# A change to a kernel

A Trainium2 kernel in raw Bass. Each change is traced through the code before it is run; then its result is given, and at the end why.

## The inputs

From the reference program:

~~~python
kernel_name = 'mk_seq_preln_d1_jaxref_r8_dc0886'
_drawn_inputs = setup_inputs
def setup_inputs(seed: int=0):
    np.random.seed(seed)
    _w = jnp.asarray
    def _L0_attn_setup():
        import jax, jax.numpy as jnp
        import numpy as np
        B, L, D = (2, 256, 128)
        H, HD = (16, 64)
        LD = 32
        key = jax.random.key(seed)
        ks = jax.random.split(key, 6)
        s = lambda fan_in: 1.0 / np.sqrt(fan_in)
        x_bld = jax.random.normal(ks[0], (B, L, D), dtype=jnp.float32)
        Wq = jax.random.normal(ks[1], (D, H, HD), dtype=jnp.float32) * s(D)
        Wkv_down = jax.random.normal(ks[2], (D, LD), dtype=jnp.float32) * s(D)
        Wk_up = jax.random.normal(ks[3], (LD, H, HD), dtype=jnp.float32) * s(LD)
        Wv_up = jax.random.normal(ks[4], (LD, H, HD), dtype=jnp.float32) * s(LD)
        Wout = jax.random.normal(ks[5], (H, HD, D), dtype=jnp.float32) * s(H * HD)
        return {'x_bld': x_bld, 'Wq': Wq, 'Wkv_down': Wkv_down, 'Wk_up': Wk_up, 'Wv_up': Wv_up, 'Wout': Wout}
    _L0_attn_in = _L0_attn_setup()
    def _L0_ffn_setup():
        import jax, jax.numpy as jnp
        import numpy as np
        TEMPERATURE = 0.5
        CAPACITY_FACTOR = 1.25
        TOP_K = 1
        key = jax.random.key(seed)
        ks = jax.random.split(key, 5)
        B, S, D, H, E = (4, 256, 128, 256, 8)
        s = 0.02
        return {'x': jax.random.normal(ks[0], (B, S, D), jnp.float32), 'gate_w': jax.random.normal(ks[1], (E, D), jnp.float32) * s, 'gate_b': jnp.zeros((E,), jnp.float32), 'rms_w': jnp.ones((E,), jnp.float32), 'w1': jax.random.normal(ks[2], (E, D, H), jnp.float32) * s, 'b1': jnp.zeros((E, H), jnp.float32), 'w2': jax.random.normal(ks[3], (E, H, D), jnp.float32) * s, 'b2': jnp.zeros((E, D), jnp.float32)}
    _L0_ffn_in = _L0_ffn_setup()
    _d = {'L0_attn_x_bld': _L0_attn_in['x_bld'], 'L0_attn_Wq': _L0_attn_in['Wq'], 'L0_attn_Wkv_down': _L0_attn_in['Wkv_down'], 'L0_attn_Wk_up': _L0_attn_in['Wk_up'], 'L0_attn_Wv_up': _L0_attn_in['Wv_up'], 'L0_attn_Wout': _L0_attn_in['Wout'], 'L0_ffn_gate_w': _L0_ffn_in['gate_w'], 'L0_ffn_gate_b': _L0_ffn_in['gate_b'], 'L0_ffn_rms_w': _L0_ffn_in['rms_w'], 'L0_ffn_w1': _L0_ffn_in['w1'], 'L0_ffn_b1': _L0_ffn_in['b1'], 'L0_ffn_w2': _L0_ffn_in['w2'], 'L0_ffn_b2': _L0_ffn_in['b2']}
    _x0 = _d['L0_attn_x_bld']
    _d['L0_attn_x_bld'] = jax.random.normal(jax.random.fold_in(jax.random.key(seed), 1), (32, 256, 128), dtype=_x0.dtype)
    del _x0
    return _d
def setup_inputs(seed=0):
    import zlib
    import numpy as np
    out = dict(_drawn_inputs(seed))
    spreads = {'L0_ffn_gate_b': (0.0, 0.1),
     'L0_ffn_rms_w': (1.0, 0.2),
     'L0_ffn_b1': (0.0, 0.1),
     'L0_ffn_b2': (0.0, 0.1)}
    factors = {}
    for name, (base, spread) in spreads.items():
        noise = np.random.default_rng([zlib.crc32(name.encode()), seed]).standard_normal(out[name].shape)
        drawn = base * np.exp(spread * noise) if base else spread * noise
        out[name] = jnp.asarray(drawn.astype(out[name].dtype))
    for name, factor in factors.items():
        out[name] = (out[name] * factor).astype(out[name].dtype)
    return out
~~~

## The kernel

This version passes the check below. Parts that the changes do not touch are left out, as marked.

~~~python
import concourse.bass as bass
from concourse import mybir
from contextlib import ExitStack
def preln_block(nc, x, Wq, Wkv, Wk_up, Wv_up, Wout, gate_w, gate_b, rms_w, w1, b1, w2, b2, out):
    F32, F32R, BF16 = mybir.dt.float32, mybir.dt.float32r, mybir.dt.bfloat16
    ALU, ACT, AX = mybir.AluOpType, mybir.ActivationFunctionType, mybir.AxisListType
    B, L, D = x.shape
    _, H, HD = Wq.shape
    C = Wkv.shape[1]
    E, _, FH = w1.shape
    P = 128
    G = P // C
    NG = H // G
    QT = L // P
    NT = B * QT
    NBUF = 3
    PR = 6
    HC = E * FH // P
    CH = 512
    CT = CH // P
    NC = NT // CT
# ... lines 22 to 29 left out
    out_tiles = out.rearrange("b (s p) d -> p (b s) d", p=P)
    keep = ExitStack()
    with keep:
        def sem(name):
            return keep.enter_context(nc.semaphore(name))
        def sb(name, shape, dt=F32):
            return keep.enter_context(nc.sbuf_tensor(name, shape, dt))
        X = sb("X", [P, NT, D])
# ... lines 38 to 41 left out
        ident = sb("ident", [P, P])
        w_raw = sb("w_raw", [P, 512])
        banks = [keep.enter_context(nc.psum_tensor(f"bank{i}", [P, 512], F32)) for i in range(2)]
        SA = keep.enter_context(nc.psum_tensor("scores_q", [P, 3, 512], F32))
        SB_ = keep.enter_context(nc.psum_tensor("scores_k", [P, 3, 512], F32))
# ... lines 47 to 64 left out
        wk_sb = Pr[1][0:C, 0:H * HD]
        wv_sb = Pr[2][0:C, 0:H * HD]
        wo_sb = Pr[3][:, 0:H * HD].rearrange("p (g o) -> p g o", o=D)
        wqT = Pr[4][:, 0:H * HD].rearrange("p (g d) -> p g d", d=D)
        wkT = Pr[5][:, 0:H * C].rearrange("p (g s c) -> p g s c", s=2, c=C)
        wvT = Pr[5][:, H * C:H * C + H // 2 * C].rearrange("p (g c) -> p g c", c=C)
# ... lines 71 to 74 left out
        Wvo = sb("Wvo", [P, NG, D], F32)
# ... lines 76 to 82 left out
        wq_in, wk_in, wv_in, wo_in = [sem(f"wq_in{i}") for i in range(2)], sem("wk_in"), sem("wv_in"), sem("wo_in")
        lat_in, ffn_in = sem("lat_in"), sem("ffn_in")
        consts, zeroed = sem("consts"), sem("zeroed")
        ones_set, selects_begun = sem("ones_set"), sem("selects_begun")
        k_zeroed, kT_ready, qT_ready, vT_ready = sem("k_zeroed"), sem("kT_ready"), sem("qT_ready"), sem("vT_ready")
        kT_copied, qT_copied, v_copied = sem("kT_copied"), sem("qT_copied"), sem("v_copied")
        A_ready, A_copied, vo_ready, vo_copied = sem("A_ready"), sem("A_copied"), sem("vo_ready"), sem("vo_copied")
        var_ready, rstd_done = sem("var_ready"), sem("rstd_done")
# ... lines 91 to 95 left out
        q_ready, q_hi_done, q_lo_done = sem("q_ready"), sem("q_hi_done"), sem("q_lo_done")
# ... lines 97 to 121 left out
        NH, RU, LAG = 4, 4, 2
# ... lines 123 to 133 left out
        h_hi = [columns(Qs[2], k) for k in range(NH)]
        h_lo = [columns(Qs[2], NH + k) for k in range(NH)]
        hid = [Pr[2][:, CH * k:CH * k + CH] for k in range(NH)]
        y = [Pr[3][:, CH * u:CH * u + CH].rearrange("p (j d) -> p j d", d=D) for u in range(2)]
        b1_rows = sb("b1_rows", [HC, P], F32)
        b1_col = sb("b1_col", [P, HC], F32)
# ... lines 140 to 145 left out
        zero_col, gelu_of_zero = sb("zero_col", [P, 1]), sb("gelu_of_zero", [P, 1])
        b2_col = sb("b2_col", [D, 1], F32)
# ... lines 148 to 151 left out
        xn2 = xx[:, :, :].rearrange("p a (s d) -> p (a s) d", d=D)
        yT = On[:, 0:2, :].rearrange("p a q -> p (a q)")
        lg = sb("lg", [P, CT, E], F32)
        lg2 = sb("lg2", [P, CT, E], F32)
        ms = sb("ms", [P, CT], F32)
        rms = sb("rms", [P, CT], F32)
        z = sb("z", [P, CT, E], F32)
        ez = sb("ez", [P, CT, E], F32)
        zmax = sb("zmax", [P, CT], F32)
        g = sb("g", [P, CT], F32)
        norm = [sb(f"norm{u}", [P, CT], F32) for u in range(2)]
        def bank_x(c):
            return SB_[:, 0, :] if after(c, 1) else banks[0][:, :]
        bank_y = SB_[:, 1, :]
        up_banks = [SB_[:, 2, :], SA[:, 0, :], SA[:, 1, :], SA[:, 2, :]]
        sum_banks = [banks[1], banks[0]]
        b1_in, gw_in, b2_in = sem("b1_in"), sem("gw_in"), sem("b2_in")
        small_ready, gwh_done, small_done, w_hi_done, w_lo_done = [sem(n_) for n_ in
            ("small_ready", "gwh_done", "small_done", "w_hi_done", "w_lo_done")]
        st2 = sb("st2", [P, CT, 6], F32)
        st2_done, aggrs_begun = sem("st2_done"), sem("aggrs_begun")
        fv = sem("fv")
        var_done, rstd2_done, xn2_done, xT2_ready, xhi_done, xlo_done = [sem(n_) for n_ in
            ("var_done", "rstd2_done", "xn2_done", "xT2_ready", "xhi_done", "xlo_done")]
        lg_ready, ms_done, rms_done, z_done, ez_done, norm_done = [sem(n_) for n_ in
            ("lg_ready", "ms_done", "rms_done", "z_done", "ez_done", "norm_done")]
        up_ready, hhi_done, hid_done, hlo_done, down_done = [sem(n_) for n_ in
            ("up_ready", "hhi_done", "hid_done", "hlo_done", "down_done")]
        gate_step, bias_added, yT_done, yT_turned, y_done = [sem(n_) for n_ in ("gate_step", "bias_added", "yT_done", "yT_turned", "y_done")]
        stored = [sem(f"stored{u}") for u in range(2)]
# ... lines 182 to 189 left out
        def after(c, k):
            return not isinstance(c, int) or c >= k
        with nc.Block() as block:
            @block.sync
            def _(sp):
                half = H * HD // 2
                sp.dma_start(wk_sb, Wk_up.rearrange("c h k -> c (h k)")).then_inc(wk_in, 16)
                sp.dma_start(X[:, 0:FIRST, :], x_tiles[:, 0:FIRST, :]).then_inc(x_in[0], 16)
                for n in range(2):
                    sp.dma_start(wq_sb[:, half * n:half * n + half],
                                 Wq.rearrange("d h k -> d (h k)")[:, half * n:half * n + half]).then_inc(wq_in[n], 16)
                def load_x(n):
                    sp.dma_start(X[:, FIRST * n:FIRST * n + FIRST, :], x_tiles[:, FIRST * n:FIRST * n + FIRST, :]).then_inc(x_in[n], 16)
                load_x(1)
                sp.dma_start(wv_sb, Wv_up.rearrange("c h k -> c (h k)")).then_inc(wv_in, 16)
                sp.dma_start(wo_sb, Wout.rearrange("(g a) k o -> (a k) g o", a=2)).then_inc(wo_in, 16)
                for n in range(2, HEAD):
                    load_x(n)
                def load_w(n):
                    if n:
                        sp.wait_ge(w_lo_done, n)
# ... lines 211 to 217 left out
                def load_small():
                    sp.dma_start(gw[:, :], gate_w).then_inc(gw_in, 16)
                    sp.dma_start(gate_rows[:, 0, :], gate_b.rearrange("(o e) -> o e", o=1)).then_inc(gw_in, 16)
                    sp.dma_start(gate_rows[:, 1, :], rms_w.rearrange("(o e) -> o e", o=1)).then_inc(gw_in, 16)
                    sp.dma_start(b2_rows[:, :], b2).then_inc(b2_in, 16)
                    sp.dma_start(b1_rows[:, :], b1.rearrange("e (a p) -> (e a) p", p=P)).then_inc(b1_in, 16)
                def stack_q(b, r, u):
                    sp.wait_ge(q_hi_done, 2 * b + 2)
                    for k, src in ((0, q_hi), (2, q_hi)):
                        for t in range(NG):
                            sp.dma_start(Qs[u][k * C:(k + 1) * C, G * t:G * t + G, :].bitcast(F32),
                                         src[t * C:(t + 1) * C, :, :].bitcast(F32)).then_inc(q_stacked[u][t], 16)
                def spread_sums(b):
                    sp.wait_ge(rden_done, b + 1)
                    if b == B - 1:
                        sp.wait_ge(on_done, b)
# ... lines 234 to 237 left out
                def stack_first(b):
                    hi, lo = queries_of(b)
                    for t in range(NG):
                        for k, src, done in ((0, hi, q_hi_done), (2, hi, q_hi_done), (1, lo, q_lo_done)):
                            sp.wait_ge(done, 2 * b + 2)
                            sp.dma_start(Qs[b][k * C:(k + 1) * C, G * t:G * t + G, :].bitcast(F32),
                                         src[t * C:(t + 1) * C, :, :].bitcast(F32)).then_inc(q_stacked[b][t], 16)
# ... lines 245 to 247 left out
                def step(i, r, u, ahead):
# ... lines 249 to 254 left out
                    elif i // 2 == 8:
                        load_small()
                    if ahead >= 2:
                        stack_q(i + 2, *turn(r, u, 2))
# ... lines 259 to 269 stand in the diff
                pool.memset(mask[:, :], 0.0).then_inc(zeroed, 1)
                pool.memset(one_t[:, :, :], 0.0).then_inc(zeroed, 1)
                pool.memset(neg_half[:, :], -0.5).then_inc(zeroed, 1)
                pool.memset(zero_col[:, :], 0.0).then_inc(zeroed, 1)
                pool.memset(ones[:, :], 1.0).then_inc(zeroed, 1)
                pool.memset(euler[:, :], 2.718281828459045).then_inc(zeroed, 1)
                pool.wait_ge(zeroed, 7)
                pool.affine_select(out=ident[:, :], in_=ident[:, :], compare_op=ALU.not_equal, fill=1.0, base=0,
                                   pattern=[[-1, P]], channel_multiplier=1).then_inc(consts, 1)
                def root(first, n, ready):
                    pool.wait_ge(var_ready, ready)
                    pool.tensor_tensor(rstd[:, first:first + n], std[:, first:first + n], neg_half[:, 0:n],
                                       ALU.pow).then_inc(rstd_done, 1)
# ... lines 283 to 289 left out
                pool.affine_select(out=one_t[:, :, :].rearrange("p t (w n) -> p t w n", n=2 * NG),
                                   in_=one_t[:, :, :].rearrange("p t (w n) -> p t w n", n=2 * NG),
                                   compare_op=ALU.not_equal, fill=1.0, base=0,
                                   pattern=[[-1, 2 * NG], [0, C // (2 * NG)], [1, 2 * NG]], channel_multiplier=0).then_inc(consts, 1)
# ... lines 294 to 309 left out
                def sum_probs(b, t, u):
                    blocks = Pr[(NG * u + t) % PR][:, :].rearrange("p (n q) -> p n q", q=P)
                    pool.wait_ge(masked, NG * b + t + 1)
                    pool.tensor_tensor(blocks[:, 3 * G:4 * G, :], blocks[:, 1:2 * G:2, :], blocks[:, 2 * G:3 * G, :],
                                       ALU.add).then_inc(summed, 1)
                def divide(b):
# ... lines 316 to 319 left out
                    pool.tensor_tensor(On[:, :, :], O_of(b)[:, :, :], rdb[:, :, :], ALU.mult).then_inc(on_done, 1)
                def rsqrt_var(c, u):
                    pool.wait_ge(var_done, c + 1)
                    pool.tensor_tensor(rstd2[u][:, :], var_eps[:, :], neg_half[:, 0:CT], ALU.pow).then_inc(rstd2_done, 1)
# ... lines 324 to 326 left out
                def gate_root(c):
                    pool.wait_ge(ms_done, c + 1)
                    pool.tensor_tensor(rms[:, :], ms[:, :], neg_half[:, 0:CT], ALU.pow).then_inc(rms_done, 1)
# ... lines 330 to 337 left out
                def step(i, r, u, ahead):
# ... lines 339 to 360 left out
                    if i and AHEAD - 1 + i < B:
# ... lines 362 to 364 left out
                divide(B - 1)
                def chunk_step(c, r, u, more):
                    if more:
                        rsqrt_var(c + 1, 1 - u)
                        gates(c + 1)
                chunks(pool, chunk_step)
# ... lines 371 to 378 stand in the diff
                    ins = act.activation(wkT[half, :, s, :], SB_[half, 2, 0:H // 2 * C].rearrange("p (g c) -> p g c", c=C), ACT.Copy)
                ins.then_inc(kT_copied, 1)
                for n in range(2):
                    act.wait_ge(qT_ready, n + 1)
                    act.activation(wqT[:, 4 * n:4 * n + 4, :], SB_[:, n, :].rearrange("p (g d) -> p g d", d=D),
# ... lines 384 to 390 stand in the diff
                                   scale=float(HD) ** -0.5).then_inc(A_copied, 1)
# ... lines 392 to 398 stand in the diff
                    act.activation(xT_hi[:, :], banks[0][:, 0:L], ACT.Copy)
                    act.activation(xnT[:, :], banks[0][:, 0:L], ACT.Copy).then_inc(xT_copied, 1)
                def high_latents(b, u):
                    act.wait_ge(lat_ready, b + 1)
                    act.activation(Ls[u][0:KS, :], banks[0][0:KS, 0:L], ACT.Copy)
                    act.activation(Ln[u][:, :, :].rearrange("p s c -> p (s c)"), banks[0][:, L:L + QT * C],
                                   ACT.Copy).then_inc(lat_hi_done, 1)
                def high_queries(b, before):
# ... lines 407 to 409 left out
                    for k in range(2):
                        act.wait_ge(q_ready, 2 * b + k + 1)
                        act.activation(columns(queries_of(b)[0], k), banks[1 - k][:, :], ACT.Copy).then_inc(q_hi_done, 1)
# ... lines 413 to 417 left out
                def stack_low(b, u, some):
                    act.wait_ge(q_lo_done, 2 * b + 2)
                    for t in some:
                        act.dma_start(Qs[u][C:2 * C, G * t:G * t + G, :].bitcast(F32),
                                      q_lo[t * C:t * C + C, :, :].bitcast(F32)).then_inc(q_stacked[u][t], 16)
                def copy_o(b, t):
                    act.wait_ge(o_ready, NG * b + t + 1)
                    if 1 <= b < B - 1:
                        act.wait_ge(on_done, b)
                    act.activation(O_of(b)[:, t, :], banks[int(t != 1)][:, 0:L], ACT.Copy).then_inc(o_copied, 1)
                def exps(b, t, u):
# ... lines 429 to 432 left out
                        act.wait_ge(d_ready, b - 1)
                    bank = score_banks(b, t)
                    act.activation(Pr[(NG * u + t) % PR][:, 0:PG], bank[:, :, :].rearrange("p a q -> p (a q)"), ACT.Exp).then_inc(exp_done, 1)
# ... lines 436 to 450 stand in the diff
                        copy_xT(i + 2)
                    if not ahead:
                        high_x(0, 0)
                        exps(i, 0, u)
                        exps(i, 1, u)
                        exps(i, 2, u)
# ... lines 457 to 464 stand in the diff
                        high_latents(i + 2, (u + 2) % NBUF)
                    exps(i, 1, u)
                    if ahead == 1:
                        act.wait_ge(small_done, 1)
                    if ahead >= 2:
                        high_queries(i + 2, turn(r, u, 1))
                    exps(i, 2, u)
                    if ahead >= 2:
                        stack_low(i + 2, turn(r, u, 2)[1], (0, 1))
                    copy_o(i, 0)
                    copy_o(i, 1)
                    if ahead >= 2:
                        stack_low(i + 2, turn(r, u, 2)[1], (2, 3))
                    exps(i, 3, u)
                    if ahead:
                        stack_m(i + 1, *turn(r, u, 1))
                    copy_o(i, 2)
                    copy_o(i, 3)
                    if i % 2 and i // 2 < WP:
                        act.wait_ge(ffn_in, 16 * (i // 2 + 1))
                        act.activation(weight_piece(i // 2, 0), w_raw[:, :], ACT.Copy).then_inc(w_hi_done, 1)
                batches(act, step)
                def chunk_step(c, r, u, more):
# ... lines 488 to 500 stand in the diff
                dve.memset(wkT, 0.0).then_inc(k_zeroed, 1)
                for u in range(NBUF):
                    ins = dve.memset(Ls[u][KS:P, :].bitcast(F32), -1.0)
# ... lines 504 to 506 left out
                def token_stats(piece, first, n):
                    dve.wait_ge(x_in[first // FIRST], 16)
                    for k in range(first, first + n):
                        ins = dve.bn_stats(stats[:, k, :], X[:, k, :])
                    ins.then_inc(stats_done, 1)
                    dve.wait_ge(stats_done, piece + 1)
                    for k in range(first, first + n):
# ... lines 514 to 516 left out
                    dve.tensor_scalar(std[:, first:first + n], mv[:, first:first + n, 1], EPS, None,
                                      ALU.add).then_inc(var_ready, 1)
                def normalize(b):
                    if later(b, 1):
                        dve.wait_ge(xT_ready, b)
                    for s in range(QT):
                        n = bass.ds(b * QT + s, 1)
                        ins = dve.tensor_scalar(xn[:, s, :], X[:, n, :].rearrange("p o d -> p (o d)"),
                                                mv[:, n, 0:1].rearrange("p o d -> p (o d)"), rstd[:, n],
                                                ALU.subtract, ALU.mult)
                    ins.then_inc(xn_ready, 1)
# ... lines 528 to 531 left out
                def low_queries(b, before):
                    if before is not None:
                        for t in range(NG):
                            dve.wait_ge(q_stacked[before[1]][t], 16 * 3 * (before[0] + 1))
                    for k in range(2):
                        dve.wait_ge(q_hi_done, 2 * b + k + 1)
                        hi, lo = queries_of(b)
                        dve.tensor_tensor(columns(lo, k), banks[1 - k][:, :], columns(hi, k).bitcast(F32),
                                          ALU.subtract).then_inc(q_lo_done, 1)
                def maxima(b, t, some=(0, 1, 2)):
                    bank = query_banks(b, t)
# ... lines 543 to 555 left out
                def split_max(b, r, u):
# ... lines 557 to 560 left out
                    dve.tensor_copy(m_hi[:, :], SA[0:H * QT, 0, 0:P]).then_inc(mhi_done, 1)
                    dve.wait_ge(mhi_done, b + 1)
                    dve.tensor_tensor(m_lo[:, :], SA[0:H * QT, 0, 0:P], m_hi[:, :].bitcast(F32), ALU.subtract).then_inc(m_done, 1)
                def invert_sums(b):
                    dve.wait_ge(d_ready, b + 1)
                    if later(b, 1):
                        dve.wait_ge(rdb_in, 16 * QT * NG * b)
                    dve.reciprocal(rden[:, :], banks[0][:, 0:P]).then_inc(rden_done, 1)
                def residual(b):
                    dve.wait_ge(out_ready, b + 1)
                    xb = X[:, bass.ds(b * QT, QT), :]
                    dve.tensor_tensor(xb, banks[0][:, 0:L].rearrange("p (s d) -> p s d", d=D), xb, ALU.add).then_inc(x1_done, 1)
# ... lines 573 to 577 left out
                def chunk_aggr(c, u):
# ... lines 579 to 584 left out
                    dve.tensor_scalar(var_eps[:, :], mv2[u][:, :, 1], EPS, None, ALU.add).then_inc(var_done, 1)
                def normalize_chunk(c, u):
                    dve.wait_ge(rstd2_done, c + 1)
                    if after(c, 1):
                        dve.wait_ge(xT2_ready, c)
                    for k in range(CT):
                        n = bass.ds(c * CT + k, 1)
                        ins = dve.tensor_scalar(xn2[:, k, :], X[:, n, :].rearrange("p o d -> p (o d)"), mv2[u][:, k, 0:1],
                                                rstd2[u][:, k:k + 1], ALU.subtract, ALU.mult)
                    ins.then_inc(xn2_done, 1)
# ... lines 595 to 597 left out
                def gate_in(c):
                    dve.wait_ge(lg_ready, c + 1)
                    parts = bank_x(c)[:, 0:CT * 2 * E].rearrange("p (j a e) -> p j a e", a=2, e=E)
                    dve.tensor_tensor(lg2[:, :, :], parts[:, :, 0, :], gate_bc[:, 0:1, :].to_broadcast([P, CT, E]),
                                      ALU.add).then_inc(bias_added, 1)
                    dve.wait_ge(bias_added, c + 1)
                    dve.tensor_tensor(lg[:, :, :], lg2[:, :, :], parts[:, :, 1, :], ALU.add).then_inc(fv, 1)
                    dve.wait_ge(fv, 6 * c + 2)
                    dve.tensor_tensor(lg2[:, :, :], lg[:, :, :], lg[:, :, :], ALU.mult).then_inc(fv, 1)
                    dve.wait_ge(fv, 6 * c + 3)
                    dve.tensor_reduce(g[:, :], lg2[:, :, :], axis=AX.X, op=ALU.add).then_inc(fv, 1)
                    dve.wait_ge(fv, 6 * c + 4)
                    dve.tensor_scalar(ms[:, :], g[:, :], 1.0 / E, 1.1920928955078125e-07, ALU.mult, ALU.add).then_inc(ms_done, 1)
                def gate_max(c):
                    dve.wait_ge(rms_done, c + 1)
                    dve.tensor_tensor(lg2[:, :, :], lg[:, :, :], rms[:, :].unsqueeze(2).to_broadcast([P, CT, E]), ALU.mult).then_inc(fv, 1)
                    dve.wait_ge(fv, 6 * c + 5)
                    dve.tensor_tensor(lg[:, :, :], lg2[:, :, :], gate_bc[:, 1:2, :].to_broadcast([P, CT, E]), ALU.mult).then_inc(fv, 1)
                    dve.wait_ge(fv, 6 * c + 6)
                    dve.tensor_reduce(zmax[:, :], lg[:, :, :], axis=AX.X, op=ALU.max).then_inc(gate_step, 1)
                    dve.wait_ge(gate_step, 5 * c + 1)
                    dve.tensor_tensor(z[:, :, :], lg[:, :, :], zmax[:, :].unsqueeze(2).to_broadcast([P, CT, E]), ALU.subtract).then_inc(z_done, 1)
                def gate_out(c, u):
                    dve.wait_ge(ez_done, c + 1)
                    dve.tensor_reduce(ms[:, :], ez[:, :, :], axis=AX.X, op=ALU.add).then_inc(gate_step, 1)
# ... lines 623 to 625 left out
                    dve.tensor_scalar(zmax[:, :], g[:, :], 1e-06, None, ALU.add).then_inc(gate_step, 1)
# ... lines 627 to 629 left out
                    dve.tensor_tensor(norm[u][:, :], g[:, :], ms[:, :], ALU.mult).then_inc(norm_done, 1)
                def low_hidden(c, k):
                    dve.wait_ge(hid_done, HC * c + k + 1)
                    dve.tensor_tensor(h_lo[k % NH], hid[k % NH], h_hi[k % NH].bitcast(F32),
                                      ALU.subtract).then_inc(hlo_done, 1)
                def add_bias(c, u):
                    dve.wait_ge(down_done, HC * c + HC)
# ... lines 637 to 642 stand in the diff
                        dve.wait_ge(stored[u], 16 * r)
                    dve.wait_ge(norm_done, c + 1)
                    for k in range(CT):
                        n = bass.ds(c * CT + k, 1)
                        ins = dve.scalar_tensor_tensor(y[u][:, k, :], bank_y[:, k * D:k * D + D], norm[u][:, k:k + 1],
                                                       X[:, n, :].rearrange("p o d -> p (o d)"), ALU.mult, ALU.add)
                    ins.then_inc(y_done, 1)
                def small_weights():
                    dve.wait_ge(small_ready, 1)
                    dve.tensor_copy(gw_parts[:, 0, :], banks[0][:, HC:HC + E]).then_inc(gwh_done, 1)
                    dve.wait_ge(gwh_done, 1)
                    dve.tensor_tensor(gw_parts[:, 1, :], banks[0][:, HC:HC + E], gw_parts[:, 0, :].bitcast(F32), ALU.subtract)
                    dve.tensor_copy(gate_bc[:, 0, :], banks[0][:, HC + E:HC + 2 * E])
                    dve.tensor_scalar(gate_bc[:, 1, :], banks[0][:, HC + 2 * E:HC + 3 * E], 2.0, None, ALU.mult)
                    dve.tensor_copy(b1_col[:, :], banks[0][:, 0:HC])
                    dve.tensor_copy(b2_col[:, :], banks[0][:, D:D + 1]).then_inc(small_done, 1)
# ... lines 659 to 665 left out
                dve.wait_ge(rstd_done, 1)
                normalize(0)
                token_stats(1, FIRST * 1, FIRST)
                normalize(1)
                dve.wait_ge(A_copied, 1)
                dve.scalar_tensor_tensor(A_lo[:, :, :].rearrange("p h c -> p (h c)"), SA[:, 0, :], float(HD) ** -0.5,
                                         A_hi[:, :, :].rearrange("p h c -> p (h c)").bitcast(F32), ALU.mult,
                                         ALU.subtract).then_inc(A_lo_done, 1)
                low_latents(0, 0)
# ... lines 675 to 689 stand in the diff
                    if i == B - 5:
# ... lines 691 to 696 stand in the diff
                        if ahead:
                            maxima(i + 1, t, (1, 2) if t == 1 and ahead >= 2 else (0, 1, 2))
                        if t == 0 and ahead >= 2:
                            maxima(i + 1, 1, (0,))
                            low_latents(i + 2, (u + 2) % NBUF)
                        if t == 1 and ahead >= 2:
# ... lines 703 to 727 stand in the diff
                            chunk_stats(c + 1)
                            chunk_aggr(c + 1, 1 - u)
                        if k == 6 and after(c, 1):
                            finish(c - 1, r - (1 - u), 1 - u)
                        if more and k == 8:
                            normalize_chunk(c + 1, 1 - u)
                        if k == 6 and not after(c, 1):
                            residual(B - 2)
                        if k == 12 and not after(c, 1):
                            residual(B - 1)
                        if k == 10:
                            gate_out(c, u)
                        if more and k == 11:
                            low_x(c + 1, 1 - u)
                        if more and k == 13:
                            gate_in(c + 1)
                        if more and k == 14:
# ... lines 745 to 760 stand in the diff
                        ins = pe.transpose(SB_[:, n, g * D:g * D + D], wq_sb[:, (4 * n + g) * P:(4 * n + g) * P + P], ident[:, :])
                    ins.then_inc(qT_ready, 1)
                def weights_A(n):
                    pe.wait_ge(qT_copied, n + 1)
                    for g in range(4 * n, 4 * n + 4):
                        ins = pe.matmul(SA[:, 0, g * 2 * C:g * 2 * C + 2 * C], wqT[:, g, :],
                                        wkT[:, g, :, :].rearrange("p s c -> p (s c)"), start=True, stop=True)
                    if n == 1:
                        ins.then_inc(A_ready, 1)
                def weights_vo():
                    pe.wait_ge(wo_in, 16)
                    pe.wait_ge(v_copied, 1)
# ... lines 773 to 779 stand in the diff
                    pe.wait_ge(xn_ready, b + 1)
                    for s in range(QT):
                        ins = pe.transpose(banks[0][:, s * P:s * P + P], xn[:, s, :], ident[:, :])
                    ins.then_inc(xT_ready, 1)
                def latents_by_token(b):
                    pe.wait_ge(xT_copied, b + 1)
                    for s in range(QT):
                        pe.matmul(banks[0][:, L + s * C:L + s * C + C], xnT[:, s * P:s * P + P], wlat[:, :],
                                  start=True, stop=True)
                def latents(b):
                    pe.wait_ge(xT_lo_done, b + 1)
                    for m, (w, xs) in enumerate(((wlat_hi, xT_hi), (wlat_lo, xT_hi), (wlat_hi, xT_lo))):
                        ins = pe.matmul(banks[0][0:KS, 0:L], w[:, :, :].rearrange("p k c -> p (k c)"), xs[:, :],
# ... lines 793 to 801 left out
                def scores(b, t, u, some=(0, 1, 2)):
                    bank = query_banks(b, t)
# ... lines 804 to 818 left out
                def scores_T(b, t, u):
                    K = KS + 2
                    bank = score_banks(b, t)
# ... lines 822 to 866 left out
                def transpose_max(b):
                    pe.wait_ge(max_done, 3 * NG * (b + 1))
                    pe.transpose(SA[0:H * QT, 0, 0:P], qmax[:, :, :].rearrange("p h s -> p (h s)"),
                                 ident[:, :]).then_inc(mT_ready, 1)
# ... lines 871 to 877 left out
                def logits(c, u):
                    pe.wait_ge(xlo_done, c + 1)
                    for k in range(CT):
                        tok = slice(k * P, k * P + P)
                        at = k * 2 * E
# ... lines 883 to 887 left out
                def up(c, k, u):
                    if k >= RU or after(c, 1):
                        pe.wait_ge(hid_done, HC * c + k + 1 - RU)
# ... lines 891 to 893 left out
                    ins.then_inc(up_ready, 1)
                def down(c, k, u):
                    pe.wait_ge(hid_done, HC * c + k + 1)
                    pe.wait_ge(hlo_done, HC * c + k + 1)
# ... lines 898 to 900 left out
                    ins.then_inc(down_done, 1)
                def turn_y(c):
                    pe.wait_ge(yT_done, c + 1)
                    if after(c, 1):
                        pe.wait_ge(y_done, c)
                    for j in range(CT):
                        ins = pe.transpose(bank_y[:, j * D:j * D + D], yT[:, j * P:j * P + P], ident[:, :])
                    ins.then_inc(yT_turned, 1)
                def turn_small():
                    pe.wait_ge(gw_in, 48)
                    pe.wait_ge(b2_in, 16)
                    pe.wait_ge(b1_in, 16)
                    pe.transpose(banks[0][:, 0:HC], b1_rows[:, :], ident[0:HC, 0:HC])
                    pe.transpose(banks[0][:, HC:HC + E], gw[:, :], ident[0:E, 0:E])
# ... lines 915 to 921 stand in the diff
                weights_A(0)
                transpose_x(0)
                weights_A(1)
# ... lines 925 to 937 stand in the diff
                latents(1)
                queries(1, 0)
# ... lines 940 to 951 stand in the diff
                        pe.wait_ge(rden_done, i)
                        transpose_chunk(0)
                        pe.wait_ge(m_stacked[u], 32 * (r + 1))
                        pe.wait_ge(exp_done, NG * i)
# ... lines 956 to 962 left out
                        weigh(i, 0, u, banks[1])
# ... lines 964 to 976 left out
                        weigh(i, 3, u, banks[1])
                        sums(i, u, banks[0])
                        return
                    for t in range(NG):
                        if ahead:
                            if not (t == 1 and ahead >= 2):
# ... lines 983 to 985 left out
                            elif t == 1:
                                scores(i + 1, t, u1, (2,) if ahead >= 2 else (0, 1, 2))
                            else:
                                scores(i + 1, t, u1, (0, 1))
# ... lines 990 to 995 stand in the diff
                                turn_small()
                            pe.wait_ge(m_stacked[u], 32 * (r + 1))
                        if t > 0 or later(i, 1):
                            pe.wait_ge(exp_done, NG * i + t)
                        scores_T(i, t, u)
                        if t > 1 and ahead:
                            scores(i + 1, t, u1, (2,))
                        if t == 0 and ahead >= 2:
# ... lines 1004 to 1014 left out
                        if t == 2:
                            if ahead >= 2:
                                pe.wait_ge(q_lo_done, 2 * i + 5)
# ... lines 1018 to 1020 left out
                            if ahead >= 2:
                                pe.wait_ge(q_lo_done, 2 * i + 6)
# ... lines 1023 to 1038 left out
                def chunk_step(c, r, u, more):
                    for k in range(HC):
                        if k > 2 or after(c, 1):
                            up(c, k, u)
                        if k >= LAG:
                            if k == LAG and after(c, 2):
                                pe.wait_ge(yT_done, c - 1)
                            elif k == LAG and after(c, 1):
                                pe.wait_ge(x1_done, B)
                            elif k == LAG:
                                pe.wait_ge(o_copied, NG * B)
                            down(c, k - LAG, u)
                        elif after(c, 1):
                            down(c - 1, HC + k - LAG, 1 - u)
                        if k == 4 and after(c, 1):
                            turn_y(c - 1)
                        if k == 5 and not after(c, 1):
                            pe.wait_ge(rden_done, B)
                            project(B - 2, banks[0])
                        if k == 10 and not after(c, 1):
                            pe.wait_ge(x1_done, B - 1)
                            project(B - 1, banks[0])
                        if more and k == 9:
                            transpose_chunk(c + 1)
                        if more and k == 12:
                            logits(c + 1, 1 - u)
# ... lines 1065 to 1071 stand in the diff
    import numpy as _np
    import concourse.bacc as _bacc
    from concourse import mybir as _mybir
    from concourse.bass_utils import run_bass_kernel_spmd as _run
# ... lines 1076 to 1086 left out
~~~

## The check

Each version is built for the chip and then run in the instruction-level simulator with its race detector on. The run must end, and the outputs must be finite and agree with the reference within bounds. A version can fail by a data race, a semaphore race, a deadlock, NaN or inf, wrong values, a read of memory that it has not written, or a refusal by the build. The simulator fills memory that was never written with NaN and refuses most reads of bytes that still belong to an earlier tile.

## Change 1, to the kernel above

~~~diff
--- before.py
+++ after.py
@@ -259,11 +259,18 @@
                 batches(sp, step)
                 spread_sums(B - 1)
                 def chunk_step(c, r, u, more):
+                    if not more:
+                        for n in range(2):
+                            first = c * CT + n * CT // 2
+                            sp.wait_ge(y_done, NC + n)
+                            sp.dma_start(out_tiles[:, first:first + CT // 2, :],
+                                         y[u][:, n * CT // 2:n * CT // 2 + CT // 2, :]).then_inc(stored[u], 16)
+                        return
                     sp.wait_ge(y_done, c + 1)
                     sp.dma_start(out_tiles[:, bass.ds(c * CT, CT), :], y[u][:, :, :]).then_inc(stored[u], 16)
                 chunks(sp, chunk_step)
                 for u in range(2):
-                    sp.wait_ge(stored[u], 16 * (NC // 2))
+                    sp.wait_ge(stored[u], 16 * (NC // 2 + u))
             @block.gpsimd
             def _(pool):
                 pool.memset(ident[:, :], 0.0).then_inc(zeroed, 1)
@@ -371,8 +378,9 @@
             @block.scalar
             def _(act):
                 act.dma_start(wlat[:, :], Wkv).then_inc(lat_in, 16)
+                act.wait_ge(zeroed, 7)
+                act.activation(gelu_of_zero[:, :], zero_col[:, :], ACT.Copy)
                 act.wait_ge(k_zeroed, 1)
-                act.wait_ge(zeroed, 7)
                 act.wait_ge(kT_ready, 1)
                 for s in range(2):
                     half = slice(HD * s, HD * s + HD)
@@ -384,7 +392,7 @@
                                    ACT.Copy).then_inc(qT_copied, 1)
                 def copy_v():
                     act.wait_ge(vT_ready, 1)
-                    act.activation(wvT, SB_[:, 2, H // 2 * C:H * C].rearrange("p (g c) -> p g c", c=C), ACT.Copy).then_inc(v_copied, 1)
+                    act.activation(wvT, banks[1][:, 0:H // 2 * C].rearrange("p (g c) -> p g c", c=C), ACT.Copy).then_inc(v_copied, 1)
                 def copy_A():
                     act.wait_ge(A_ready, 1)
                     act.activation(A_hi[:, :, :].rearrange("p h c -> p (h c)"), SA[:, 0, :], ACT.Copy,
@@ -392,7 +400,7 @@
                 def copy_vo():
                     act.wait_ge(vo_ready, 1)
                     for s in range(2):
-                        ins = act.activation(Wvo[:, s::2, :], SB_[:, s, 0:NG // 2 * D].rearrange("p (t o) -> p t o", o=D), ACT.Copy)
+                        ins = act.activation(Wvo[:, s::2, :], banks[s][:, 0:NG // 2 * D].rearrange("p (t o) -> p t o", o=D), ACT.Copy)
                     ins.then_inc(vo_copied, 1)
                 def copy_xT(b):
                     act.wait_ge(xT_ready, b + 1)
@@ -436,15 +444,23 @@
                 copy_xT(0)
                 copy_A()
                 high_latents(0, 0)
-                copy_v()
                 high_queries(0, None)
                 copy_xT(1)
-                copy_vo()
                 high_latents(1, 1)
                 high_queries(1, None)
+                copy_v()
+                copy_vo()
                 def high_x(c, u):
                     act.wait_ge(xT2_ready, c + 1)
                     act.activation(x_hi[u], bank_x(c), ACT.Copy).then_inc(xhi_done, 1)
+                def hidden(c, k):
+                    act.wait_ge(up_ready, HC * c + k + 1)
+                    if k >= NH or after(c, 1):
+                        act.wait_ge(down_done, HC * c + k + 1 - NH)
+                    act.activation(h_hi[k % NH][:, :], up_banks[k % RU], ACT.Gelu,
+                                   bias=b1_col[:, k:k + 1]).then_inc(hhi_done, 1)
+                    act.activation(hid[k % NH][:, :], up_banks[k % RU], ACT.Gelu,
+                                   bias=b1_col[:, k:k + 1]).then_inc(hid_done, 1)
                 stack_m(0, 0, 0)
                 def step(i, r, u, ahead):
                     if ahead >= 2:
@@ -457,8 +473,10 @@
                         copy_o(i, 0)
                         exps(i, 3, u)
                         act.activation(gelu_of_zero[:, :], zero_col[:, :], ACT.Gelu)
-                        for t in range(1, NG):
-                            copy_o(i, t)
+                        copy_o(i, 1)
+                        copy_o(i, 2)
+                        hidden(0, 0)
+                        copy_o(i, 3)
                         return
                     exps(i, 0, u)
                     if ahead >= 2:
@@ -488,13 +506,8 @@
                     for k in range(HC):
                         if more and k == 10:
                             high_x(c + 1, 1 - u)
-                        act.wait_ge(up_ready, HC * c + k + 1)
-                        if k >= NH or after(c, 1):
-                            act.wait_ge(down_done, HC * c + k + 1 - NH)
-                        act.activation(h_hi[k % NH][:, :], up_banks[k % RU], ACT.Gelu,
-                                       bias=b1_col[:, k:k + 1]).then_inc(hhi_done, 1)
-                        act.activation(hid[k % NH][:, :], up_banks[k % RU], ACT.Gelu,
-                                       bias=b1_col[:, k:k + 1]).then_inc(hid_done, 1)
+                        if k or after(c, 1):
+                            hidden(c, k)
                 chunks(act, chunk_step)
             @block.vector
             def _(dve):
@@ -637,6 +650,18 @@
                     if after(c, 1):
                         dve.wait_ge(yT_turned, c)
                     dve.tensor_scalar(yT[:, :], sum_banks[u][:, :], b2_col[:, :], None, ALU.add).then_inc(yT_done, 1)
+                def last_bias(n):
+                    half = slice(n * CH // 2, n * CH // 2 + CH // 2)
+                    dve.wait_ge(down_done, HC * NC)
+                    dve.wait_ge(yT_turned, NC - 1)
+                    dve.tensor_scalar(yT[:, half], sum_banks[1][:, half], b2_col[:, :], None, ALU.add).then_inc(yT_done, 1)
+                def last_finish(n):
+                    dve.wait_ge(yT_turned, NC + n)
+                    for k in range(n * CT // 2, n * CT // 2 + CT // 2):
+                        at = (NC - 1) * CT + k
+                        ins = dve.scalar_tensor_tensor(y[1][:, k, :], bank_y[:, k * D:k * D + D], norm[1][:, k:k + 1],
+                                                       X[:, at, :], ALU.mult, ALU.add)
+                    ins.then_inc(y_done, 1)
                 def finish(c, r, u):
                     dve.wait_ge(yT_turned, c + 1)
                     if after(c, 2):
@@ -675,15 +700,15 @@
                 low_queries(0, None)
                 token_stats(2, FIRST * 2, FIRST)
                 low_latents(1, 1)
-                low_queries(1, None)
-                dve.wait_ge(rstd_done, 2)
-                normalize(2)
                 dve.wait_ge(consts, 3)
                 maxima(0, 0)
+                low_queries(1, None)
                 maxima(0, 1)
                 maxima(0, 2)
                 maxima(0, 3)
                 split_max(0, 0, 0)
+                dve.wait_ge(rstd_done, 2)
+                normalize(2)
                 def step(i, r, u, ahead):
                     if i and AHEAD - 1 + i < B:
                         batch_stats(AHEAD - 1 + i)
@@ -691,6 +716,8 @@
                         chunk_stats(0)
                     if i == B - 4:
                         chunk_aggr(0, 0)
+                    if not ahead:
+                        normalize_chunk(0, 0)
                     if later(i, 1):
                         invert_sums(i - 1)
                     for t in range(NG):
@@ -703,25 +730,24 @@
                             low_queries(i + 2, turn(r, u, 1))
                         if t == 1 and ahead == 1:
                             small_weights()
-                        if t == 2 and ahead == 1:
-                            normalize_chunk(0, 0)
                         if t == 1 and not ahead:
                             low_x(0, 0)
                             dve.wait_ge(small_done, 1)
                             gate_in(0)
                     if i and ahead:
                         residual(i - 1)
-                    if not ahead:
-                        gate_max(0)
                     if ahead:
                         split_max(i + 1, *turn(r, u, 1))
                     if ahead >= 3:
                         dve.wait_ge(rstd_done, HEAD if i + 3 < AHEAD else HEAD + i + 4 - AHEAD)
                         normalize(i + 3)
                 batches(dve, step)
-                invert_sums(B - 1)
                 def chunk_step(c, r, u, more):
                     for k in range(HC):
+                        if k == 2 and not after(c, 1):
+                            invert_sums(B - 1)
+                        if k == 3 and not after(c, 1):
+                            gate_max(0)
                         if k == 2 and after(c, 1):
                             add_bias(c - 1, 1 - u)
                         if more and k == 4:
@@ -745,16 +771,19 @@
                             gate_max(c + 1)
                         low_hidden(c, k)
                 chunks(dve, chunk_step)
-                add_bias(NC - 1, 1)
-                finish(NC - 1, NC // 2 - 1, 1)
+                last_bias(0)
+                last_bias(1)
+                dve.wait_ge(stored[1], 16 * (NC // 2 - 1))
+                dve.wait_ge(norm_done, NC)
+                last_finish(0)
+                last_finish(1)
             @block.tensor
             def _(pe):
                 pe.wait_ge(consts, 1)
-                def turn_small_weights(v, w):
+                def turn_small_weights(bank, w, ready):
                     for g in range(H // 2):
-                        at = (v * H // 2 + g) * C
-                        ins = pe.transpose(SB_[:, 2, at:at + C], w[:, g * P:g * P + P], ident[0:C, 0:C])
-                    ins.then_inc((kT_ready, vT_ready)[v], 1)
+                        ins = pe.transpose(bank[:, g * C:g * C + C], w[:, g * P:g * P + P], ident[0:C, 0:C])
+                    ins.then_inc(ready, 1)
                 def turn_queries(n):
                     pe.wait_ge(wq_in[n], 16)
                     for g in range(H // 4):
@@ -773,7 +802,7 @@
                     for h in range(H):
                         g, s, t, j = h // 2, h % 2, h % G, h // G
                         rows = slice(HD * s, HD * s + HD)
-                        ins = pe.matmul(SB_[C * j:C * j + C, s, t // 2 * D:t // 2 * D + D], wvT[rows, g, :], wo_sb[rows, g, :],
+                        ins = pe.matmul(banks[s][C * j:C * j + C, t // 2 * D:t // 2 * D + D], wvT[rows, g, :], wo_sb[rows, g, :],
                                         start=True, stop=True)
                     ins.then_inc(vo_ready, 1)
                 def transpose_x(b):
@@ -915,7 +944,7 @@
                     pe.matmul(banks[0][:, HC + E:HC + 3 * E], ones[0:1, :], gate_rows[:, :, :].rearrange("o a e -> o (a e)"), start=True, stop=True)
                     pe.matmul(banks[0][:, D:D + 1], b2_rows[:, :], ones[:, 0:1], start=True, stop=True).then_inc(small_ready, 1)
                 pe.wait_ge(wk_in, 16)
-                turn_small_weights(0, wk_sb)
+                turn_small_weights(SB_[:, 2, :], wk_sb, kT_ready)
                 turn_queries(0)
                 turn_queries(1)
                 pe.wait_ge(kT_copied, 1)
@@ -925,13 +954,10 @@
                 pe.wait_ge(wlat_done, 1)
                 latents_by_token(0)
                 latents(0)
-                pe.wait_ge(wv_in, 16)
-                turn_small_weights(1, wv_sb)
                 pe.wait_ge(A_lo_done, 1)
                 queries(0, 0)
                 pe.wait_ge(lat_lo_done, 1)
                 queries(0, 1)
-                weights_vo()
                 pe.wait_ge(q_lo_done, 2)
                 transpose_x(1)
                 latents_by_token(1)
@@ -940,12 +966,14 @@
                 pe.wait_ge(lat_lo_done, 2)
                 queries(1, 1)
                 pe.wait_ge(ones_set, 1)
-                pe.wait_ge(vo_copied, 1)
                 for t in range(NG):
                     pe.wait_ge(q_stacked[0][t], 16 * 3)
                     scores(0, t, 0)
+                pe.wait_ge(q_lo_done, 4)
+                pe.wait_ge(wv_in, 16)
+                turn_small_weights(banks[1], wv_sb, vT_ready)
+                weights_vo()
                 transpose_max(0)
-                pe.wait_ge(q_lo_done, 4)
                 def step(i, r, u, ahead):
                     r1, u1 = turn(r, u, 1)
                     if not ahead:
@@ -990,6 +1018,8 @@
                         if t == 0:
                             if later(i, 1):
                                 pe.wait_ge(rden_done, i)
+                            if i == 0:
+                                pe.wait_ge(vo_copied, 1)
                             if ahead >= 2:
                                 transpose_x(i + 2)
                             else:
@@ -1065,7 +1095,12 @@
                 chunks(pe, chunk_step)
                 for k in range(HC - LAG, HC):
                     down(NC - 1, k, 1)
-                turn_y(NC - 1)
+                pe.wait_ge(y_done, NC - 1)
+                for n in range(2):
+                    pe.wait_ge(yT_done, NC + n)
+                    for j in range(n * CT // 2, n * CT // 2 + CT // 2):
+                        ins = pe.transpose(bank_y[:, j * D:j * D + D], yT[:, j * P:j * P + P], ident[:, :])
+                    ins.then_inc(yT_turned, 1)
 _INS = ["L0_attn_x_bld", "L0_attn_Wq", "L0_attn_Wkv_down", "L0_attn_Wk_up", "L0_attn_Wv_up", "L0_attn_Wout", "L0_ffn_gate_w",
         "L0_ffn_gate_b", "L0_ffn_rms_w", "L0_ffn_w1", "L0_ffn_b1", "L0_ffn_w2", "L0_ffn_b2"]
 def kernel(**inputs):
~~~

### Trace

1. The diff, in order.
 - sp: the last chunk is stored in two halves on `y_done` 16 and 17; the final `stored[1]` target grows by 16.
 - act start: `zeroed` wait moves up and a Copy writes `gelu_of_zero`.
 - `copy_v` and `copy_vo` read `banks[1]` and `banks[s]` instead of SB_, and are issued after `high_queries(1, None)`.
 - `hidden(c, k)` is factored out; `hidden(0, 0)` moves into the last batch, before `copy_o(i, 3)`.
 - dve: `last_bias`, `last_finish` added; prologue reordered; `normalize_chunk(0, 0)`, `gate_max(0)`, `invert_sums(B - 1)` move later.
 - pe: v transposes and `weights_vo` move after scores(0) into `banks`; new `vo_copied` wait at i == 0; the last `turn_y` is split in two.

2. Sizes: B=32, P=128, C=32, G=4, NG=4, QT=2, NT=64, HC=16, CT=4, NC=16, CH=512.

3. Store counts. `finish` runs for chunks 0 to 14, so `y_done` reaches 15; `last_finish(0)` and `(1)` make it 16 and 17, matching `sp.wait_ge(y_done, NC + n)`. `stored[0]` gets 8 DMAs, 128 = 16*8. `stored[1]` gets 7 plus 2, 144 = 16*(8+1). The two halves share a semaphore, but the only wait over them is for the whole 144. Before rewriting y[1], DVE waits `stored[1]` 112, the seven earlier stores, and the two new DMAs cannot start until that rewrite increments `y_done`. The counts close.

4. First Copy into `gelu_of_zero`: `zero_col` is one of the seven memsets counted by `zeroed` 7, waited just above. ScalarE may read and write SBUF. Closed.

5. Does the v path clobber `banks`? Queries of batch 1 sit in `banks[1 - k]`; `low_queries` reads each after `q_hi_done`, so `q_lo_done` 4 means both ACT and DVE have finished both banks. PE waits for 4 and then `wv_in`, and transposes v into `banks[1][:, 0:256]`. `weights_vo` waits `wo_in` and `v_copied` before writing `banks[0]` and `banks[1]`. The next printed user of `banks[0]` on PE, `transpose_x(i + 2)` in step 0, now follows `pe.wait_ge(vo_copied, 1)`. `copy_vo` reads `banks[s]` columns 0:256, and NG//2*D = 256. Closed.

6. Do the scores of batch 0 overwrite SB_ while ACT still reads it? The remaining ACT reads of SB_ are the kT and qT copies; PE waits `kT_copied` and `qT_copied` before `weights_A`, ahead of scores. That is why the removed `vo_copied` wait is no longer needed there. Closed.

7. Does the prologue cycle? PE reaches scores(0) after `lat_lo_done` 2, which DVE supplies in `low_latents(1, 1)` before `maxima(0, 0)`. `low_queries(1)` follows, needing `q_hi_done` 4 from ACT's `high_queries(1)`, issued before `copy_v`. PE then gets `q_lo_done` 4, turns v, ACT copies, and `transpose_max(0)` lets `split_max` go. `normalize(2)` comes later, and `transpose_x(2)` needs it only in step 0. No printed cycle. The aliases hold: exps of batch 0 write Pr[2] (wv_sb) and Pr[3] (wo_sb) only after ACT has waited `vT_ready` and `vo_ready`.

8. Is Pr[2] free when `hidden(0, 0)` writes it? Batch 31 has u=1 and uses Pr[4], Pr[5], Pr[0], Pr[1]. Pr[2] held batch 30's t=2. PE's sums of batch 30 precede `up(0, 0)` in PE order, and the `up_ready` wait covers them. `b1_col` is covered by ACT's `small_done` wait in step 30. Where PE issues `up(0, 0)` in the last step is left out. The printed chunk loop starts at k=3 for c=0, so three ups precede it; no printed line makes them need `copy_o(31, 3)`, since the `o_copied` wait of 128 comes at k == LAG.

9. Moved DVE work. `normalize_chunk(0, 0)` now opens step 31, ahead of `transpose_chunk(0)`, which follows `rden_done` 31. `invert_sums(31)` runs at k=2 of chunk 0 and PE waits `rden_done` 32 at k=5; before that PE needs only `hlo_done` up to 3, and DVE issues `low_hidden(0, 2)` right after the inversion. `gate_max(0)` at k=3 precedes `gate_out` at k=10, so the gate order stands. Pool's own order is partly left out.

10. The tail on SBUF. `last_bias(0)` writes yT columns 0:256 after `yT_turned` 15; `last_bias(1)` writes 256:512. PE's half 0 reads 0:256 after `yT_done` 16, half 1 reads 256:512 after 17. The SBUF halves are disjoint and ordered.

11. The tail on PSUM. `bank_y = SB_[:, 1, :]` is 512 fp32 per partition, 2 KiB: one bank. PE half 0 writes its columns 0:256 (j=0, 1) and raises `yT_turned` to 16. PE half 1 writes columns 256:512 (j=2, 3) of the same bank, waiting only for `yT_done` 17. On DVE, after `last_bias(1)`, `last_finish(0)` waits `yT_turned` 16, `stored[1]` 112 and `norm_done` 16, then reads `bank_y` columns 0:256 through `scalar_tensor_tensor`.

12. Does anything order `last_finish(0)` against PE half 1? DVE's wait of 16 is met by half 0 alone; 17 is asked for only in `last_finish(1)`. PE's sole guard against readers is `pe.wait_ge(y_done, NC - 1)`, 15, met by chunk 14. Half 1 does not wait for `y_done` 16. Nothing orders them in either direction, and the timing makes them meet: completion of `last_bias(1)` releases PE half 1, and it is also the instruction right in front of `last_finish(0)` on DVE.

13. Do disjoint columns save it? The Trainium skill's page on PSUM says that a TensorE write and a VectorE access in one bank and quadrant at once raise a collision, disjoint columns included, with mostly wrong data for the reader. Both accesses span all 128 partitions, so all quadrants coincide. The replaced `turn_y` wrote all four blocks before its single increment, so the old `finish` had no such overlap.

14. Weighing: the prologue moves, early hidden tile, counts and SBUF halves close on printed waits. The split last chunk leaves a same-bank PE write and DVE read unordered, at the end of every run. The forecast is a PSUM bank conflict reported as a data race; the remaining doubt is whether the detector treats disjoint columns of one bank as a conflict.

Verdict before the run: it fails with a data race (chance of passing: 10 in 100).

### Result

The version failed with a data race.

~~~text
PsumBankConflict: PSUM bank conflict (core 0): DVE READ(scores_k) and the earlier PE WRITE(scores_k) both use PSUM bank 6, partitions 0-31, and nothing orders them: the earlier instruction is PE instruction #6336 and engine DVE is only synchronized with PE instructions through #6334.
Prior Instruction I-14492 :  PE Matmult out=[dt.float32@scores_k_set+896:[[1536, 128], [1, 128]]] in=[dt.float32@ident_set:[[128, 128], [1, 128]], dt.float32@On_set+384:[[1024, 128], [1, 128]]] start_tensor_calc=True stop_tensor_calc=True is_transpose=True tile_size=(128, 128) tile_position=(0, 0)  update:S[yT_turned]++1
Current Instruction I-7466 : DVE TensorScalarPtr wait:S[yT_turned]>=16 out=[dt.float32@probs3_set+512:[[2048, 128], [1, 128]]] in=[dt.float32@scores_k_set+512:[[1536, 128], [1, 128]], dt.float32@norm1_set:[[4, 128], [1, 1]], dt.float32@X_set+7680:[[8192, 128], [1, 128]]] op0=AluOpType.mult reverse0=False op1=AluOpType.add reverse1=False apply_transpose=False is_tensor_scalar_addr=False is_scalar_tensor_tensor=True is_tensor_tensor_scan=False negate_second_output=False 
~~~

## Trying a fix

Step 12 found this. Prior PE #6336 writes offset 896 = 512 + 384, so j=3; DVE's wait for `yT_turned` 16 covers PE only through #6334, j=1. Each tail half needs its own bank; `sum_banks[0]` is idle after chunk 14, so the overlap of the halves can stay.

~~~diff
--- before.py
+++ after.py
@@ -660,5 +660,5 @@
                     for k in range(n * CT // 2, n * CT // 2 + CT // 2):
                         at = (NC - 1) * CT + k
-                        ins = dve.scalar_tensor_tensor(y[1][:, k, :], bank_y[:, k * D:k * D + D], norm[1][:, k:k + 1],
+                        ins = dve.scalar_tensor_tensor(y[1][:, k, :], (bank_y, sum_banks[0])[n][:, k * D:k * D + D], norm[1][:, k:k + 1],
                                                        X[:, at, :], ALU.mult, ALU.add)
                     ins.then_inc(y_done, 1)
@@ -1100,5 +1100,5 @@
                     pe.wait_ge(yT_done, NC + n)
                     for j in range(n * CT // 2, n * CT // 2 + CT // 2):
-                        ins = pe.transpose(bank_y[:, j * D:j * D + D], yT[:, j * P:j * P + P], ident[:, :])
+                        ins = pe.transpose((bank_y, sum_banks[0])[n][:, j * D:j * D + D], yT[:, j * P:j * P + P], ident[:, :])
                     ins.then_inc(yT_turned, 1)
 _INS = ["L0_attn_x_bld", "L0_attn_Wq", "L0_attn_Wkv_down", "L0_attn_Wk_up", "L0_attn_Wv_up", "L0_attn_Wout", "L0_ffn_gate_w",
~~~

Half 1 now writes `banks[1]` while `last_finish(0)` reads `bank_y`. Its previous reader, `add_bias(14)`, raised `yT_done` to 15, and PE waits for 17; `last_bias` reads `banks[0]`. `last_finish(1)` reads the new bank after `yT_turned` 17. No count or allocation changes. The risk is a left-out user of `banks[1]`, since the body of `down` is not printed, or a fault the first one hid; both look small. Chance of passing: 92 in 100.

The patched version passed the check.

The patched version passed the check; it was not run on a chip. Giving the write and read of half 1 another bank cures the fault and keeps the two halves overlapping. "Each tail half needs its own bank" is too strong: a wait for `y_done` 16 before PE half 1 would also order the pair, at the cost of that overlap. The forecast rightly marked the body of `down` as left out.

## Why change 1 failed

The deciding rule, from the Trainium skill's page on PSUM and enforced by the check, is that two engines must be ordered per bank and quadrant, not per address. In the code before the change, `turn_y` wrote all four blocks before its one increment, so no TensorE write was pending when `finish` read the bank.

A chip would be exposed too: the same page gives TensorE-write against VectorE-read collisions as measured, mostly with wrong data for the reader. This kernel was not run there.

The trace in hindsight. The forecast was right, by the right cause: steps 11 and 12 decided it and step 13 supplied the rule. Step 9 is false in "before that PE needs only `hlo_done` up to 3": at k=5 `down(c, k - LAG)` is down(0, 3) and stands before `pe.wait_ge(rden_done, B)`, so `hlo_done` 4 is needed, and `hid_done` 4 and `o_copied` 128 as well. The conclusion survives, since `invert_sums(B - 1)` at k=2 precedes `low_hidden(0, 3)`. Step 8 rested on the unprinted place of up(0, 0), and step 9 on Pool's partly unprinted order, so step 14 claims too much where it says that the early hidden tile closes on printed waits. The result settles step 14's doubt: disjoint columns of one bank do count as a conflict.

To carry over. When a PSUM handover is split into halves with a semaphore count each, check whether the second half's TensorE write shares a bank and quadrant with the first half's reader; disjoint columns and correct counts do not order them.
